# A change to a kernel

A Trainium2 kernel in raw Bass. Each change is traced through the code before it is run; then its result is given, and at the end why.

## The inputs

From the reference program:

~~~python
kernel_name = 'mk_hybrid_d1_jaxref_r8_8fa387'
~~~

The reference program's inputs, by name, type and shape:

~~~text
L0_attn_a_x: float32 [32, 256, 128]
L0_attn_a_Wq: float32 [128, 128]
L0_attn_a_bq: float32 [128]
L0_attn_a_Wk: float32 [128, 128]
L0_attn_a_bk: float32 [128]
L0_attn_a_Wv: float32 [128, 128]
L0_attn_a_bv: float32 [128]
L0_attn_a_Wa: float32 [128, 1]
L0_attn_a_ba: float32 [1]
L0_attn_a_Wb: float32 [128, 1]
L0_attn_a_bb: float32 [1]
L0_attn_a_Wg: float32 [128, 128]
L0_attn_a_bg: float32 [128]
L0_attn_a_Wo: float32 [128, 128]
L0_attn_a_bo: float32 [128]
L0_attn_b_W_in: float32 [128, 772]
L0_attn_b_conv_w: float32 [512, 4]
L0_attn_b_conv_b: float32 [512]
L0_attn_b_dt_bias: float32 [4]
L0_attn_b_A_log: float32 [4]
L0_attn_b_D: float32 [4]
L0_attn_b_norm_w: float32 [256]
L0_attn_b_W_out: float32 [256, 128]
L0_ffn_w_gate: int32 [384, 128]
L0_ffn_w_up: int32 [384, 128]
L0_ffn_w_down: int32 [128, 384]
~~~

## The kernel

This version passes the check below. Parts that the changes do not touch are left out, as marked.

~~~python
import concourse.bass as bass
from concourse import mybir
from contextlib import ExitStack
BATCH, SEQ, DIM = 32, 256, 128
HIDDEN = 384
HEADS, HEAD_DIM, STATE = 4, 64, 128
INNER = HEADS * HEAD_DIM
TAPS = 4
CHUNK = 32
PROJ = 2 * INNER + 2 * STATE + HEADS
P = 128
TILES = BATCH * SEQ // P
GROUP_TILES = 4
GROUP = GROUP_TILES * P
STREAMS = 2
PAIRS = TILES // (GROUP_TILES * STREAMS)
PAIR_COLS = STREAMS * GROUP
# ... lines 18 to 20 left out
FF_BLOCKS = HIDDEN // P
# ... lines 22 to 39 left out
def build(nc, x_in, Wq, bq, Wk, bk, Wv, bv, Wa, ba, Wb, bb, Wg, bg, Wo, bo,
          W_in, conv_w, conv_b, dt_bias, A_log, D_skip, norm_w, W_out,
          w_gate, w_up, w_down, tables, out):
    f32, f16, i32 = mybir.dt.float32, mybir.dt.float16, mybir.dt.int32
    ALU, ACT, AX = mybir.AluOpType, mybir.ActivationFunctionType, mybir.AxisListType
    ds = bass.ds
    ctx = ExitStack()
    with ctx:
        def sb(name, shape, dt=f32):
            return ctx.enter_context(nc.sbuf_tensor(name, shape, dt))
        def sem(name):
            return ctx.enter_context(nc.semaphore(name))
        def upto(n, u):
            return STREAMS * n + u + 1
        paced = []
        def pace(name):
            paced.append(sem(name))
            return paced[-1]
        x_all = sb("x_all", [P, TILES * DIM])
# ... lines 59 to 72 left out
        wout_sb = sb("wout_sb", [P, INNER_BLOCKS, DIM])
        wout_raw = sb("wout_raw", [P, INNER_BLOCKS, DIM])
# ... lines 75 to 80 left out
        aexp_row = sb("aexp_row", [P, HEADS])
        aneg_row = sb("aneg_row", [P, HEADS])
        ff_int = sb("ff_int", [P, 3, HIDDEN], i32)
        ff_raw = sb("ff_raw", [P, 3, HIDDEN])
# ... lines 85 to 91 stand in the diff
        stats = [sb(f"stats{u}", [P, GROUP_TILES, 6]) for u in U]
        mv = [sb(f"mv{u}", [P, GROUP_TILES, 2]) for u in U]
# ... lines 94 to 105 stand in the diff
        ARENA = 20 * GROUP + 64
        arena = [sb(f"arena{u}", [P, ARENA]) for u in U]
        def carver():
            at = [0]
            def carve(cols):
                a, at[0] = at[0], at[0] + cols
                assert at[0] <= ARENA, at[0]
                return [arena[u][:, a:a + cols] for u in U]
            return carve
        carve = carver()
        kb, ksq, kn, kT = carve(GROUP), carve(GROUP), carve(GROUP), carve(GROUP)
        vtok, qT, gT, xb = carve(GROUP), carve(GROUP), carve(GROUP), carve(GROUP)
        gam, LT, PT = carve(BATCHES * TRI), carve(BATCHES * TRI), carve(BATCHES * TRI)
        Tm, Rm, WT, og = carve(GROUP), carve(GROUP), carve(GROUP), carve(GROUP)
# ... lines 120 to 123 left out
        xbc = [carve(GROUP) for _ in range(CONV_BLOCKS)]
        siluz = [carve(GROUP) for _ in range(INNER_BLOCKS)]
# ... lines 126 to 129 left out
        yT = [carve(GROUP) for _ in range(INNER_BLOCKS)]
        ysq = [carve(GROUP) for _ in range(INNER_BLOCKS)]
# ... lines 132 to 139 left out
        bank = [[ctx.enter_context(nc.psum_tensor(f"bank{u}_{k}", [P, GROUP], f32)) for k in range(4)]
                for u in U]
        first_x_in, second_x_in, rest_x_in, x_out = (sem(n) for n in ("first_x_in", "second_x_in", "rest_x_in", "x_out"))
        tables_in, attn_in, later_in = sem("tables_in"), sem("attn_in"), sem("later_in")
# ... lines 144 to 151 stand in the diff
                              "w0_mm", "corr_mm", "WT_mm", "PT_mm", "OT_mm", "y_mm"))
        kb_done, v_done, ablog_done, ab_done, q_done, g_done, ksq_done, kss_done, kmax_done, kinv_done, kn_done, kT_done = (
            pace(n) for n in ("kb_done", "v_done", "ablog_done", "ab_done", "q_done", "g_done", "ksq_done", "kss_done",
                              "kmax_done", "kinv_done", "kn_done", "kT_done"))
        gam_done, LTraw_done, LT_done, w0_done, v1_done, WT_done, PT_done, og_done, xb_done = (
            pace(n) for n in ("gam_done", "LTraw_done", "LT_done", "w0_done", "v1_done",
                              "WT_done", "PT_done", "og_done", "xb_done"))
# ... lines 159 to 173 stand in the diff
            sem(n) for n in ("dt_mm", "e_done", "decay_done", "decay1_done", "dAT_mm", "back_mm")]
        ATTN_DMAS = 14
        LATER_DMAS = 8 + CONV_BLOCKS + INNER_BLOCKS + HEADS
        def tile4(ap):
            return ap.rearrange("p (t c) -> p t c", t=GROUP_TILES)
        def cols(k):
            return slice(k * P, (k + 1) * P)
# ... lines 181 to 192 left out
        def nth(n):
            return n + 1
        def taps_upto(i, r, s):
            return TAPS_ALL * i + 2 * (TAPS - 1) * (r // 2) + 2 * (s - 1) + r % 2 + 1
        def x_parts(run, i, u):
            return nth(run * (PAIRS + 1 - u) + i + 1)
        def group_cols(pair, u):
            return ds(pair * PAIR_COLS + u * GROUP, GROUP)
# ... lines 201 to 208 left out
        def _(sp):
            x_tok = x_in.rearrange("b (c p) d -> p (b c) d", p=P)
            x_sb = x_all[:, :].rearrange("p (n d) -> p n d", d=DIM)
            step = GROUP_TILES * STREAMS
            for u in U:
# ... lines 214 to 216 left out
            def load(dst, src, loaded):
                sp.dma_start(dst, src).then_inc(loaded, 16)
# ... lines 219 to 225 left out
            for dst, src in ((bab_row[:, 0:1], ba), (bab_row[:, 1:2], bb), (bk_row[:, :], bk), (bv_row[:, :], bv)):
                load(dst, row(src), attn_in)
# ... lines 228 to 237 left out
            load(ff_int[:, 0, :].rearrange("p (k d) -> p k d", d=DIM), w_gate.rearrange("(k p) d -> p k d", p=P), later_in)
            load(ff_int[:, 1, :].rearrange("p (k d) -> p k d", d=DIM), w_up.rearrange("(k p) d -> p k d", p=P), later_in)
# ... lines 240 to 254 left out
            for k in range(PAIRS):
                for u in U:
                    sp.wait_ge(x_done, upto((PHASES - 1) * PAIRS + k + 1, u))
# ... lines 258 to 261 left out
        def _(pool):
# ... lines 263 to 265 left out
            nc.gpsimd.memset(dstep[:, :], 0.0).then_inc(consts_set, 1)
            pool.wait_ge(consts_set, 4)
            def ln_rstd(k, u):
# ... lines 269 to 274 stand in the diff
                    pool.wait_ge(rest_x_in, 16 * (PAIRS - 2))
                    pool.wait_ge(second_x_in, 16)
                    pool.wait_ge(first_x_in, 16 * STREAMS)
                    pool.wait_ge(xb_done, upto(ib, v))
                    pool.wait_ge(x_done, upto(ib, v))
                    nc.gpsimd.tensor_tensor(tile4(xb[v]), tile4(x_all[:, group_cols(ib, v)]),
                                            bo_row[:, :].unsqueeze(1).broadcast_to([P, GROUP_TILES, P]),
                                            ALU.add).then_inc(xb_done, 1)
                if iu is not None:
                    ln_rstd(iu + 1, u)
                if jf is not None:
# ... lines 286 to 294 left out
            for u in U:
                ln_rstd(0, u)
# ... lines 297 to 299 left out
            with pool.Fori(0, PAIRS - 1) as i:
                attention_half(1, i, 0, i, i + 1)
                attention_half(0, i + 1, 1, i, i + 1)
# ... lines 303 to 320 stand in the diff
                    for h in range(HEADS):
                        pool.wait_ge(hgam_done[u], nth(HEADS * iu + h + 1))
                        pool.wait_ge(cb_done[u], nth(BATCHES * (iu + 1)))
                        pool.wait_ge(hy_mm[u], nth(HEADS * iu + (h - 1 if h >= 2 else 0)))
                        nc.gpsimd.tensor_tensor(score[h % 2][u], cb[u], hgam[h % 2][u], ALU.mult).then_inc(score_done[u], 1)
                    for r in range(INNER_BLOCKS):
                        pool.wait_ge(ydt_done[u], nth(INNER_BLOCKS * iu + r + 1))
                        pool.wait_ge(sz_done[u], nth(INNER_BLOCKS * (iu + 1)))
                        nc.gpsimd.tensor_tensor(yT[r][u], yT[r][u], siluz[r][u], ALU.mult).then_inc(yT_done[u], 1)
                if v is not None:
                    ln_rstd(2 * PAIRS + jf + 1, v)
                if u is not None:
# ... lines 333 to 336 left out
            with pool.Fori(0, PAIRS - 1) as i:
# ... lines 338 to 340 left out
            ffn(1)
        @block.scalar
        def _(act):
# ... lines 344 to 349 stand in the diff
                                     ACT.Copy).then_inc(T_done[u], 1)
            def R_out(u, i, level):
                act.wait_ge(R_mm[u], nth(LEVELS * i + level + 1))
                if level == 0:
                    nc.scalar.activation(Rm[u], bank[u][0][:, :], ACT.Copy).then_inc(R_done[u], 1)
                elif level < LEVELS - 1:
                    nc.scalar.activation(halves(Rm[u], level, 1), halves(bank[u][0][:, :], level, 1),
                                         ACT.Copy).then_inc(R_done[u], 1)
                else:
                    nc.scalar.activation(halves(Rm[u], level, 1), packed(bank[u][0][:, 0:GROUP // 2], level),
                                         ACT.Copy).then_inc(R_done[u], 1)
            def attention_half(u, iu, v, ib, jf):
                inverse, end, begin = iu is not None, ib is not None, jf is not None
                if end:
                    act.wait_ge(w0_mm, upto(ib + 1, v))
                    nc.scalar.activation(w0tok[v], bank[v][3][:, 0:BATCHES * P], ACT.Copy).then_inc(w0_done, 1)
                if inverse:
                    R_out(u, iu, 0)
                if end:
                    act.wait_ge(WT_mm, upto(ib + 1, v))
                    nc.scalar.activation(WT[v], bank[v][1][:, :], ACT.Copy).then_inc(WT_done, 1)
# ... lines 371 to 388 left out
                if begin:
                    act.wait_ge(q_mm, upto(jf + 1, v))
                    act.wait_ge(PT_mm, upto(jf, v))
                    nc.scalar.activation(qT[v], bank[v][3][:, :], ACT.Identity, bias=bq_col[:, :]).then_inc(q_done, 1)
                if inverse:
                    R_out(u, iu, 3)
                if begin:
                    act.wait_ge(kT_mm, upto(jf + 1, v))
                    nc.scalar.activation(kT[v], bank[v][1][:, :], ACT.Copy).then_inc(kT_done, 1)
# ... lines 398 to 403 stand in the diff
                    nc.scalar.activation(gT[v], bank[v][1][:, :], ACT.Sigmoid, bias=bg_col[:, :]).then_inc(g_done, 1)
                if inverse:
# ... lines 406 to 411 stand in the diff
                                 ACT.Copy).then_inc(W_set[0], 1)
            for u in U:
                feature_major(0, u, 3)
# ... lines 415 to 418 left out
            nc.scalar.activation(ff_raw[:, :, :], ff_int[:, :, :], ACT.Copy).then_inc(ff_float, 1)
            with act.Fori(0, PAIRS - 1) as i:
                attention_half(1, i, 0, i, i + 1)
                attention_half(0, i + 1, 1, i, i + 1)
            attention_half(1, PAIRS - 1, 0, PAIRS - 1, None)
# ... lines 424 to 430 stand in the diff
                def high_x(k, i, u):
                    act.wait_ge(xnT_done, upto(k + 1, u))
                    nc.scalar.activation(xh[u][:, :], xnT[u][:, :], ACT.Copy).then_inc(xh_done[u], 1)
                def next_x(u, i):
                    k = (2 * run + 1) * PAIRS + i + 1
                    act.wait_ge(up_mm[u], nth(FF_BLOCKS * (i + 1 + PAIRS * run)))
                    feature_major(k, u, 0)
                    if u == 0 or not (isinstance(i, int) and i == PAIRS - 1):
                        high_x(k, i + 1, u)
                def ffn_half(u, i, prev):
                    n = FF_BLOCKS * (i + PAIRS * run)
                    def gate(j):
                        act.wait_ge(gate_mm[u], nth(n + j + 1))
# ... lines 444 to 461 stand in the diff
                with act.Fori(0, PAIRS - 1) as i:
                    ffn_half(1, i, i)
                    ffn_half(0, i + 1, i)
                ffn_half(1, PAIRS - 1, PAIRS - 1)
# ... lines 466 to 468 left out
            def space_half(u, iu, v, jf):
                end, begin = u is not None, v is not None
                def first_tap(r):
                    act.wait_ge(conv_mm[v], nth(CONV_BLOCKS * jf + r + 1))
                    act.wait_ge(ydt_done[v], nth(INNER_BLOCKS * jf))
                    nc.scalar.activation(xbc[r][v], bank[v][(0, 3, 1, 0)[r]][:, :], ACT.Identity,
                                         scale=convw_sb[:, r, TAPS - 1:TAPS],
                                         bias=convb_sb[:, r:r + 1]).then_inc(conv_init[v], 1)
# ... lines 477 to 479 left out
                def silu_z(r):
                    act.wait_ge(z_mm[v], nth(INNER_BLOCKS * jf + r + 1))
# ... lines 482 to 494 left out
                if begin and v == 0:
                    act.wait_ge(back_mm, nth(jf + 1))
                    act.wait_ge(habc_mm[0], nth(HEADS * jf))
                    act.wait_ge(decay1_done, nth(jf))
                    nc.scalar.activation(decay[:, :], bank[0][2][:, 0:ROWS], ACT.Exp).then_inc(decay_done, 1)
                elif begin:
                    act.wait_ge(decay_done, nth(jf + 1))
                    act.wait_ge(habc_mm[v], nth(HEADS * jf))
                    nc.scalar.activation(decay1[:, :], decay[:, DT:2 * DT], ACT.Copy).then_inc(decay1_done, 1)
# ... lines 504 to 508 left out
                    silu_x(1)
                    first_tap(3)
                    silu_z(0)
                if end:
# ... lines 513 to 518 stand in the diff
                    for b in range(BATCHES):
                        act.wait_ge(cb_mm[v], nth(BATCHES * jf + b + 1))
                        act.wait_ge(score_done[v], nth(HEADS * jf))
                        nc.scalar.activation(cb[v][:, b * TRI:(b + 1) * TRI], bank[v][1 + b][:, 0:TRI],
                                             ACT.Copy).then_inc(cb_done[v], 1)
            space_half(None, None, 0, 0)
            space_half(0, 0, 1, 0)
            with act.Fori(0, PAIRS - 1) as i:
# ... lines 527 to 531 left out
        def _(dve):
            def stats_of(k, u, pair, behind=1):
                if not isinstance(k, int) or k >= PAIRS:
                    dve.wait_ge(x_done, upto(k - behind, u))
                for t in range(GROUP_TILES):
                    last = nc.vector.bn_stats(stats[u][:, t, :], x_all[:, ds(pair * PAIR_COLS + u * GROUP + t * P, P)])
                last.then_inc(stats_done, 1)
                dve.wait_ge(stats_done, upto(k + 1, u))
                nc.vector.memset(carrier[u][:, :], 0.0)
# ... lines 541 to 559 stand in the diff
            dve.wait_ge(consts_set, 4)
            dve.wait_ge(attn_in, 16 * ATTN_DMAS)
            def per_tile(ap):
                return ap.unsqueeze(1).broadcast_to([P, GROUP_TILES, ap.shape[-1]])
            def masked(u, i, level):
                dve.wait_ge(Z_mm[u], nth(LEVELS * i + level + 1))
                dve.wait_ge(R_mm[u], nth(LEVELS * i))
                if level == 0:
                    nc.vector.tensor_tensor(tile4(Tm[u]), tile4(bank[u][1][:, :]), per_tile(masks[0]),
                                            ALU.mult).then_inc(W_done[u], 1)
                else:
                    n = 2 ** level
                    nc.vector.tensor_tensor(
                        halves(Wlev[level][u], level, 0).rearrange("p (t q) n -> p t q n", t=GROUP_TILES),
                        bank[u][1][:, 0:GROUP // 2].rearrange("p (t q n) -> p t q n", t=GROUP_TILES, n=n),
                        halves(masks[level], level, 0).unsqueeze(1).broadcast_to([P, GROUP_TILES, P // (2 * n), n]),
                        ALU.mult).then_inc(W_done[u], 1)
            def gated(dst, u, banks):
                for b in range(BATCHES):
                    for c in range(2):
                        last = nc.vector.scalar_tensor_tensor(
                            dst[u][:, strip(b, c)], bank[u][banks[b]][:, c * SEQ:c * SEQ + SEQ - c * P],
                            tile4(ab[u])[:, 2 * b + c, 1:2], gam[u][:, strip(b, c)], ALU.mult, ALU.mult)
                return last
            def attention_half(u, iu, v, ib, jf):
                inverse, end, begin = iu is not None, ib is not None, jf is not None
                if inverse:
                    masked(u, iu, 0)
                if end:
                    dve.wait_ge(corr_mm, upto(ib + 1, v))
                    second = tile4(vtok[v])[:, 1:GROUP_TILES:2, :]
                    nc.vector.tensor_tensor(second, second,
                                            bank[v][2][:, 0:BATCHES * P].rearrange("p (b c) -> p b c", c=P),
                                            ALU.subtract).then_inc(v1_done, 1)
                if inverse:
                    masked(u, iu, 1)
                    nxt = (iu + 1) % PAIRS
                    stats_of(iu + 1, u, nxt)
# ... lines 598 to 602 left out
                if begin:
                    dve.wait_ge(ab_mm, upto(jf + 1, v))
                    nc.vector.tensor_tensor(tile4(ablog[v]), tile4(bank[v][2][:, 0:2 * GROUP_TILES]),
                                            per_tile(bab_row[:, :]), ALU.add).then_inc(ablog_done, 1)
                    dve.wait_ge(k_mm, upto(jf + 1, v))
                    nc.vector.tensor_tensor(tile4(kb[v]), tile4(bank[v][0][:, :]), per_tile(bk_row[:, :]),
# ... lines 609 to 614 stand in the diff
                    nc.vector.tensor_tensor(tile4(vtok[v]), tile4(bank[v][1][:, :]), per_tile(bv_row[:, :]),
                                            ALU.add).then_inc(v_done, 1)
                    dve.wait_ge(ksq_done, upto(jf + 1, v))
                    nc.vector.tensor_reduce(kss[v], tile4(ksq[v]), AX.X, ALU.add).then_inc(kss_done, 1)
                    dve.wait_ge(kss_done, upto(jf + 1, v))
                    nc.vector.tensor_scalar(kss[v], kss[v], 1e-24, None, ALU.max).then_inc(kmax_done, 1)
                if end:
                    dve.wait_ge(OT_mm, upto(ib + 1, v))
                    dve.wait_ge(y_mm, upto(ib, v))
                    nc.vector.tensor_tensor(og[v], bank[v][2][:, :], gT[v], ALU.mult).then_inc(og_done, 1)
                if begin:
                    dve.wait_ge(kinv_done, upto(jf + 1, v))
                    dve.wait_ge(OT_mm, upto(jf, v))
                    nc.vector.tensor_tensor(tile4(kn[v]), tile4(kb[v]),
                                            kinv[v].unsqueeze(2).broadcast_to([P, GROUP_TILES, P]),
                                            ALU.mult).then_inc(kn_done, 1)
                if inverse:
                    masked(u, iu, 4)
                if begin:
                    dve.wait_ge(abc_mm, upto(jf + 1, v))
                    for b in range(BATCHES):
                        for c in range(2):
                            last = nc.vector.tensor_tensor_scan(
                                gam[v][:, strip(b, c)], bank[v][0][:, b * SEQ + c * P:(b + 1) * SEQ],
# ... lines 639 to 645 stand in the diff
                    dve.wait_ge(G_mm, upto(jf + 1, v))
                    dve.wait_ge(corr_mm, upto(jf, v))
                    gated(LT, v, (2, 3)).then_inc(LTraw_done, 1)
                if inverse:
                    masked(u, iu, 6)
                if end:
                    dve.wait_ge(y_mm, upto(ib + 1, v))
                    dve.wait_ge(xb_done, upto(ib + 1, v))
                    nc.vector.tensor_tensor(x_all[:, group_cols(ib, v)], bank[v][0][:, :], xb[v],
                                            ALU.add).then_inc(x_done, 1)
# ... lines 656 to 661 left out
            with dve.Fori(0, PAIRS - 1) as i:
# ... lines 663 to 669 left out
            nc.vector.scalar_tensor_tensor(widest[:, :], wmin[:, :], -1.0, wmax[:, :], ALU.mult, ALU.max).then_inc(widest_step, 1)
# ... lines 671 to 676 left out
            def ffn(run):
                phase = 2 * run + 1
                def low_x(i, u):
                    dve.wait_ge(xh_done[u], x_parts(run, i, u))
                    nc.vector.tensor_tensor(xl[u][:, :], xnT[u][:, :], xh[u][:, :], ALU.subtract).then_inc(xl_done[u], 1)
                def add_residual(u, i):
                    dve.wait_ge(down_mm, upto(i + PAIRS * run + 1, u))
                    nc.vector.scalar_tensor_tensor(x_all[:, group_cols(i, u)], bank[u][3][:, :], DEQUANT,
                                                   x_all[:, group_cols(i, u)], ALU.mult, ALU.add).then_inc(x_done, 1)
                def ffn_half(u, i, prev):
                    nxt = (i + 1) % PAIRS
                    k = phase * PAIRS + i + 1
                    n = FF_BLOCKS * (i + PAIRS * run)
                    def hidden(j):
                        dve.wait_ge(silu_done[u], nth(n + j + 1))
                        dve.wait_ge(up_mm[u], nth(n + j + 1))
                        dve.wait_ge(down_mm, upto(i + PAIRS * run, u))
# ... lines 694 to 714 stand in the diff
                    ffn_half(0, i + 1, i)
                ffn_half(1, PAIRS - 1, PAIRS - 1)
                add_residual(1, PAIRS - 1)
            ffn(0)
            dve.wait_ge(later_in, 16 * LATER_DMAS)
            for k in range(INNER_BLOCKS):
                nc.vector.tensor_scalar(wout_sb[:, k, :], wout_raw[:, k, :], normw_col[:, k:k + 1], None,
                                        ALU.mult).then_inc(prep_done, 1)
            dve.wait_ge(aexp_done, 1)
            nc.vector.tensor_scalar(aneg_row[:, :], aexp_row[:, :], -1.0, None, ALU.mult).then_inc(prep_done, 1)
            def add_residual(w, it):
                dve.wait_ge(out_mm, upto(it + 1, w))
                dve.wait_ge(rms_done, upto(it + 1, w))
                for t in range(GROUP_TILES):
                    xs = x_all[:, ds(it * PAIR_COLS + w * GROUP + t * P, P)]
                    last = nc.vector.scalar_tensor_tensor(xs, bank[w][1][:, cols(t)], rms[w][:, t:t + 1], xs,
                                                          ALU.mult, ALU.add)
                last.then_inc(x_done, 1)
            def space_half(u, iu, v, jf, ended):
                end, begin, pair_dt = u is not None, v is not None, v == 0
# ... lines 735 to 740 left out
                def taps(s, *blocks):
                    for q in blocks:
                        if s == 1:
                            dve.wait_ge(conv_init[v], nth(CONV_BLOCKS * jf + q + 1))
# ... lines 745 to 748 left out
                        nc.vector.scalar_tensor_tensor(acc, src, convw_sb[:, q, TAPS - 1 - s:TAPS - s], acc,
                                                       ALU.mult, ALU.add).then_inc(tap_done[v], 1)
                def head_decay(h):
                    dve.wait_ge(habc_mm[u], nth(HEADS * iu + h + 1))
                    dve.wait_ge(score_done[u], nth(HEADS * iu + (h - 1 if h >= 2 else 0)))
                    for b in range(BATCHES):
                        for c in range(2):
                            last = nc.vector.tensor_tensor_scan(
                                hgam[h % 2][u][:, strip(b, c)], bank[u][(3, 0)[h % 2]][:, b * SEQ + c * P:(b + 1) * SEQ],
                                eye_zero[:, 0:SEQ - c * P], 0.0, ALU.mult, ALU.add)
                    last.then_inc(hgam_done[u], 1)
                def skip(r):
                    dve.wait_ge(hy_mm[u], nth(HEADS * iu + 2 * r + 2))
# ... lines 762 to 764 left out
                    nc.vector.scalar_tensor_tensor(yT[r][u], xbc[r][u], skip_col[:, r:r + 1], bank[u][1 + r][:, :],
                                                   ALU.mult, ALU.add).then_inc(ydt_done[u], 1)
                def times_dt(r):
                    dve.wait_ge(xtok_mm[v], nth(INNER_BLOCKS * jf + r + 1))
                    dve.wait_ge(hy_mm[v], nth(HEADS * jf))
# ... lines 770 to 772 left out
                    nc.vector.tensor_tensor(
                        xt[v].rearrange(by_head, t=GROUP_TILES, h=HEADS)[:, :, 2 * r:2 * r + 2, :],
                        bank[v][(2, 3)[r]][:, :].rearrange(by_head, t=GROUP_TILES, h=2),
                        dt.unsqueeze(3).broadcast_to([P, GROUP_TILES, 2, HEAD_DIM]), ALU.mult).then_inc(xt_done[v], 1)
# ... lines 777 to 806 left out
                if pair_dt:
                    for c in SERIES:
                        prior()
                        step(nc.vector.scalar_tensor_tensor(acc_dt[:, :], acc_dt[:, :], c, w2_dt[:, :], ALU.add, ALU.mult))
                    prior()
                    step(nc.vector.scalar_tensor_tensor(acc_dt[:, :], acc_dt[:, :], 1.0, w_dt[:, :], ALU.add, ALU.mult))
                    step(nc.vector.tensor_scalar(relu_dt[:, :], z_dt[:, :], 0.0, None, ALU.max))
                    prior()
                    step(nc.vector.scalar_tensor_tensor(dt_dt[:, :], acc_dt[:, :], 2.0, relu_dt[:, :], ALU.mult, ALU.add))
                    prior()
                    step(nc.vector.tensor_tensor(
                        dA_dt[:, :].rearrange("p (t h) -> p t h", h=HEADS), dt_dt[:, :].rearrange("p (t h) -> p t h", h=HEADS),
                        aneg_row[:, :].unsqueeze(1).broadcast_to([P, STREAMS * GROUP_TILES, HEADS]), ALU.mult))
# ... lines 820 to 824 left out
                if pair_dt:
                    dve.wait_ge(dAT_mm, nth(jf + 1))
                    step(nc.vector.tensor_tensor_scan(csum[:, :], keep[0:ROWS, :], bank[0][2][0:ROWS, 0:P], 0.0,
                                                      ALU.mult, ALU.add))
# ... lines 829 to 832 left out
                    step(nc.vector.tensor_tensor(step_of_chunk[:, :, 1:CHUNK], of_chunk[:, :, 1:CHUNK],
                                                 of_chunk[:, :, 0:CHUNK - 1], ALU.subtract))
# ... lines 835 to 842 left out
                if end:
                    skip(1)
                if begin:
# ... lines 846 to 855 stand in the diff
                    dve.wait_ge(rms_done, upto(iu, u))
                    nc.vector.tensor_scalar(ms[u], bank[u][2][:, 0:GROUP_TILES], 1.0 / INNER, RMS_EPS,
                                            ALU.mult, ALU.add).then_inc(ms_done, 1)
# ... lines 859 to 862 left out
            with dve.Fori(0, PAIRS - 1) as i:
# ... lines 864 to 866 left out
            add_residual(1, PAIRS - 1)
            ffn(1)
        @block.tensor
        def _(pe):
            mm = nc.tensor.matmul
            def transposes(k, u, dst):
                pe.wait_ge(xn_done, upto(k + 1, u))
                for t in range(GROUP_TILES):
                    last = nc.tensor.transpose(bank[u][dst][:, cols(t)], xn[u][:, cols(t)], ident)
                last.then_inc(tr_done, 1)
            for s in paced:
                pe.sem_inc(s, STREAMS)
            for s in (*per_pair, *(s for pair in per_stream for s in pair)):
                pe.sem_inc(s, 1)
            pe.wait_ge(tables_in, 16)
            for u in U:
                transposes(0, u, 3)
            pe.wait_ge(attn_in, 16 * ATTN_DMAS)
            def Z_of(u, i, level):
# ... lines 886 to 888 left out
                elif level == 1:
                    pe.wait_ge(W_done[u], nth(LEVELS * i + 1))
                else:
                    pe.wait_ge(T_done[u], nth((LEVELS - 2) * i + level - 1))
                for t in range(GROUP_TILES):
                    if level == 0:
                        last = nc.tensor.transpose(bank[u][1][:, cols(t)], LT[u][:, diag(t)], ident)
                    else:
                        last = mm(packed(bank[u][1][:, half_cols(t)], level), LT[u][:, diag(t)],
                                  halves(Tm[u][:, cols(t)], level, 0), start=True, stop=True)
                last.then_inc(Z_mm[u], 1)
            def T_of(u, i, level):
                pe.wait_ge(W_done[u], nth(LEVELS * i + level + 1))
                pe.wait_ge(R_done[u], nth(LEVELS * i + level))
# ... lines 903 to 905 left out
                last.then_inc(T_mm[u], 1)
            def R_of(u, i, level):
                if level == 0:
                    pe.wait_ge(W_done[u], nth(LEVELS * i + 1))
                    pe.wait_ge(x_done, upto(i, u))
                elif level < LEVELS - 1:
                    pe.wait_ge(T_done[u], nth((LEVELS - 2) * i + level))
                else:
                    pe.wait_ge(W_done[u], nth(LEVELS * (i + 1)))
                    pe.wait_ge(R_done[u], nth(LEVELS * i + level))
# ... lines 916 to 921 left out
                last.then_inc(R_mm[u], 1)
            def attention_half(u, iu, v, ib, jf):
# ... lines 924 to 926 left out
                if end:
                    pe.wait_ge(R_done[v], nth(LEVELS * (ib + 1)))
# ... lines 929 to 962 left out
                if begin:
                    pe.wait_ge(xnT_done, upto(jf + 1, v))
# ... lines 965 to 978 left out
                if end:
# ... lines 980 to 982 left out
                    else:
                        pe.wait_ge(xnT_done, upto(ib + 2, v))
# ... lines 985 to 992 left out
                if begin:
                    mm(bank[v][3][:, :], wq_sb[:, :], xnT[v][:, :], start=True, stop=True).then_inc(q_mm, 1)
# ... lines 995 to 1011 left out
                if begin:
# ... lines 1013 to 1015 left out
                    for b in range(BATCHES):
                        for c in range(2):
                            last = mm(bank[v][2 + b][:, c * SEQ:c * SEQ + SEQ - c * P], kT[v][:, cols(2 * b + c)],
# ... lines 1019 to 1023 left out
                if begin:
                    mm(bank[v][1][:, :], wg_sb[:, :], xnT[v][:, :], start=True, stop=True).then_inc(g_mm, 1)
# ... lines 1026 to 1030 left out
                if end:
# ... lines 1032 to 1034 left out
                    for t in range(GROUP_TILES):
                        last = mm(bank[v][0][:, cols(t)], og[v][:, cols(t)], wo_sb[:, :], start=True, stop=True)
# ... lines 1037 to 1043 left out
            with pe.Fori(0, PAIRS - 1) as i:
# ... lines 1045 to 1048 left out
            for n in range(3):
                for k in range(FF_BLOCKS):
                    last = nc.tensor.transpose(bank[0][1 + n][:, cols(k)], ff_raw[:, n, cols(k)], ident)
                last.then_inc(ffT_mm, 1)
            pe.wait_ge(widest_step, 3)
            pe.wait_ge(x_done, upto(PAIRS, 0))
            nc.tensor.transpose(bank[0][0][:, 0:P], widest[:, 0:1].broadcast_to([P, P]), ident).then_inc(widest_mm, 1)
# ... lines 1056 to 1062 stand in the diff
                        if exact16:
# ... lines 1064 to 1096 stand in the diff
                with pe.Fori(0, PAIRS - 1) as i:
                    ffn_half(1, i, i)
                    ffn_half(0, i + 1, i)
                ffn_half(1, PAIRS - 1, PAIRS - 1)
                down(1, PAIRS - 1)
            def ffn(run):
                for u in U:
                    pe.wait_ge(x_done, upto((2 * run + 1) * PAIRS, u))
                fits = pe.value_load(narrow[0:1, 0:1], min_val=0, max_val=1)
                with pe.If(fits > 0):
                    ffn_of(run, True)
# ... lines 1108 to 1114 stand in the diff
            for u in U:
                pe.wait_ge(x_done, upto(2 * PAIRS, u))
            pe.wait_ge(prep_done, INNER_BLOCKS + 1)
            def space_half(u, iu, v, jf):
                end, begin, pair_dt = u is not None, v is not None, v == 0
                def conv(r):
                    mm(bank[v][(0, 3, 1, 0)[r]][:, :], win_sb[:, INNER + r * P:INNER + (r + 1) * P], xnT[v][:, :],
                       start=True, stop=True).then_inc(conv_mm[v], 1)
                def gate(r):
                    pe.wait_ge(tap_done[v], nth(taps_upto(jf, 1 + r, TAPS - 1)))
                    mm(bank[v][(3, 1)[r]][:, :], win_sb[:, cols(r)], xnT[v][:, :], start=True, stop=True).then_inc(z_mm[v], 1)
                def token_major(r):
# ... lines 1127 to 1129 left out
                    elif v == 0:
# ... lines 1131 to 1135 left out
                    last.then_inc(xtok_mm[v], 1)
                def spread_decay(w, it, h):
                    if w == 0:
                        pe.wait_ge(decay_done, nth(it + 1))
                    else:
                        pe.wait_ge(decay1_done, nth(it + 1))
                    if h == 0:
                        pe.wait_ge(xt_done[w], nth(INNER_BLOCKS * (it + 1)))
                    elif h == 1:
                        pe.wait_ge(xnT_done, upto(2 * PAIRS + it + 2, w))
                    else:
                        pe.wait_ge(hgam_done[w], nth(HEADS * it + h - 1))
# ... lines 1148 to 1152 left out
                    last.then_inc(habc_mm[w], 1)
                def head_output(h):
# ... lines 1155 to 1165 left out
                    last.then_inc(hy_mm[u], 1)
                if pair_dt:
                    pe.wait_ge(ms_done, upto(jf, 0))
                    for w in U:
                        pe.wait_ge(xnT_done, upto(2 * PAIRS + jf + 1, w))
# ... lines 1171 to 1177 left out
                if begin:
                    pe.wait_ge(xnT_done, upto(2 * PAIRS + jf + 1, v))
# ... lines 1180 to 1185 left out
                if begin:
                    pe.wait_ge(x_done, upto(2 * PAIRS + jf, v))
# ... lines 1188 to 1217 left out
                if begin:
# ... lines 1219 to 1222 left out
                    for b in range(BATCHES):
# ... lines 1224 to 1231 left out
                        last.then_inc(cb_mm[v], 1)
# ... lines 1233 to 1261 left out
~~~

## The check

Each version is built for the chip and then run in the instruction-level simulator with its race detector on. The run must end, and the outputs must be finite and agree with the reference within bounds. A version can fail by a data race, a semaphore race, a deadlock, NaN or inf, wrong values, a read of memory that it has not written, or a refusal by the build. The simulator fills memory that was never written with NaN and refuses most reads of bytes that still belong to an earlier tile.

## Change 1, to the kernel above

~~~diff
--- before.py
+++ after.py
@@ -85,7 +85,6 @@
         gateT, upT = sb("gateT", [P, HIDDEN]), sb("upT", [P, HIDDEN])
         downT = sb("downT", [P, FF_BLOCKS, DIM])
         gate16, up16 = sb("gate16", [P, HIDDEN], f16), sb("up16", [P, HIDDEN], f16)
-        down16 = sb("down16", [P, FF_BLOCKS, DIM], f16)
         wmax, wmin, widest, widest_all = (sb(n, [P, 1]) for n in ("wmax", "wmin", "widest", "widest_all"))
         narrow = sb("narrow", [P, 1], i32)
         U = range(STREAMS)
@@ -94,12 +93,12 @@
         carrier = [sb(f"carrier{u}", [P, 1]) for u in U]
         var_eps = [sb(f"var_eps{u}", [P, GROUP_TILES]) for u in U]
         rstd = [sb(f"rstd{u}", [P, GROUP_TILES]) for u in U]
+        shift = [sb(f"shift{u}", [P, GROUP_TILES]) for u in U]
         xn = [sb(f"xn{u}", [P, GROUP]) for u in U]
         xnT = [sb(f"xnT{u}", [P, GROUP]) for u in U]
         ff = [sb(f"ff{u}", [P, 2 * FF_BLOCKS, GROUP]) for u in U]
         silu_g = [ff[u][:, 0:FF_BLOCKS, :] for u in U]
         xh, xl = ([sb(f"{n}{u}", [P, GROUP], f16) for u in U] for n in ("xh", "xl"))
-        hh, hl = ([sb(f"{n}{u}", [P, FF_BLOCKS, GROUP], f16) for u in U] for n in ("hh", "hl"))
         hidT = [ff[u][:, FF_BLOCKS:, :] for u in U]
         assert LEVELS - 1 == 2 * FF_BLOCKS
         Wlev = [None] + [[ff[u][:, k, :] for u in U] for k in range(LEVELS - 1)]
@@ -144,8 +143,9 @@
         widest_step, widest_mm, narrow_set = sem("widest_step"), sem("widest_mm"), sem("narrow_set")
         consts_set, ff_float, ffT_mm, ffT_done, aexp_done, prep_done = (
             sem("consts_set"), sem("ff_float"), sem("ffT_mm"), sem("ffT_done"), sem("aexp_done"), sem("prep_done"))
-        stats_done, mv_done, var_done, rstd_done, xn_done, tr_done, xnT_done, x_done = (
-            pace(n) for n in ("stats_done", "mv_done", "var_done", "rstd_done", "xn_done", "tr_done", "xnT_done", "x_done"))
+        stats_done, mv_done, var_done, rstd_done, shift_done, xn_done, tr_done, xnT_done, x_done = (
+            pace(n) for n in ("stats_done", "mv_done", "var_done", "rstd_done", "shift_done", "xn_done", "tr_done",
+                              "xnT_done", "x_done"))
         down_mm = pace("down_mm")
         k_mm, v_mm, ab_mm, q_mm, g_mm, kT_mm, abc_mm, G_mm, w0_mm, corr_mm, WT_mm, PT_mm, OT_mm, y_mm = (
             pace(n) for n in ("k_mm", "v_mm", "ab_mm", "q_mm", "g_mm", "kT_mm", "abc_mm", "G_mm",
@@ -159,15 +159,15 @@
         ms_mm, out_mm, ms_done, rms_done = (pace(n) for n in ("ms_mm", "out_mm", "ms_done", "rms_done"))
         Z_mm, T_mm, R_mm, W_done, T_done, R_done = ([sem(f"{n}{u}") for u in U] for n in
                                                     ("Z_mm", "T_mm", "R_mm", "W_done", "T_done", "R_done"))
-        xh_done, xl_done, gate_mm, up_mm, silu_done, hid_done, hh_done, hl_done = ([sem(f"{n}{u}") for u in U] for n in (
-            "xh_done", "xl_done", "gate_mm", "up_mm", "silu_done", "hid_done", "hh_done", "hl_done"))
+        xh_done, xl_done, gate_mm, up_mm, silu_done, hid_done = ([sem(f"{n}{u}") for u in U] for n in (
+            "xh_done", "xl_done", "gate_mm", "up_mm", "silu_done", "hid_done"))
         conv_mm, z_mm, xtok_mm, cb_mm, habc_mm, hy_mm = ([sem(f"{n}{u}") for u in U] for n in (
             "conv_mm", "z_mm", "xtok_mm", "cb_mm", "habc_mm", "hy_mm"))
         conv_init, tap_done, xbc_done, sz_done, xt_done, cb_done = ([sem(f"{n}{u}") for u in U] for n in (
             "conv_init", "tap_done", "xbc_done", "sz_done", "xt_done", "cb_done"))
         hgam_done, score_done, ydt_done, yT_done, ysq_done = ([sem(f"{n}{u}") for u in U] for n in (
             "hgam_done", "score_done", "ydt_done", "yT_done", "ysq_done"))
-        per_stream = (xh_done, xl_done, gate_mm, up_mm, silu_done, hid_done, hh_done, hl_done, Z_mm, T_mm, R_mm, W_done, T_done, R_done, conv_mm, z_mm, xtok_mm, cb_mm, habc_mm, hy_mm, conv_init,
+        per_stream = (xh_done, xl_done, gate_mm, up_mm, silu_done, hid_done, Z_mm, T_mm, R_mm, W_done, T_done, R_done, conv_mm, z_mm, xtok_mm, cb_mm, habc_mm, hy_mm, conv_init,
                       tap_done, xbc_done, sz_done, xt_done, cb_done, hgam_done, score_done, ydt_done, yT_done, ysq_done)
         W_set, dt_step = [sem(f"W_set{u}") for u in U], sem("dt_step")
         per_pair = dt_mm, e_done, decay_done, decay1_done, dAT_mm, back_mm = [
@@ -269,6 +269,7 @@
                 pool.wait_ge(mv_done, upto(k + 1, u))
                 nc.gpsimd.tensor_tensor(var_eps[u][:, :], mv[u][:, :, 1], eps_cols[:, :], ALU.add).then_inc(var_done, 1)
                 pool.wait_ge(var_done, upto(k + 1, u))
+                pool.wait_ge(xn_done, upto(k, u))
                 nc.gpsimd.tensor_tensor(rstd[u][:, :], var_eps[u][:, :], half_neg[:, :], ALU.pow).then_inc(rstd_done, 1)
             def attention_half(u, iu, v, ib, jf):
                 if ib is not None:
@@ -303,18 +304,9 @@
             attention_half(1, PAIRS - 1, 0, PAIRS - 1, None)
             attention_half(None, None, 1, PAIRS - 1, None)
             def ffn(run):
-                def ffn_half(u, i, prev):
-                    n = FF_BLOCKS * (i + PAIRS * run)
-                    ln_rstd((2 * run + 1) * PAIRS + i + 1, u)
-                    for j in range(FF_BLOCKS):
-                        pool.wait_ge(hh_done[u], nth(n + j + 1))
-                        nc.gpsimd.tensor_tensor(hl[u][:, j, :], hidT[u][:, j, :], hh[u][:, j, :],
-                                                ALU.subtract).then_inc(hl_done[u], 1)
-                ffn_half(0, 0, None)
-                with pool.Fori(0, PAIRS - 1) as i:
-                    ffn_half(1, i, i)
-                    ffn_half(0, i + 1, i)
-                ffn_half(1, PAIRS - 1, PAIRS - 1)
+                for i in range(PAIRS):
+                    for u in U:
+                        ln_rstd((2 * run + 1) * PAIRS + i + 1, u)
             ffn(0)
             def space_half(u, iu, v, jf):
                 if u is not None:
@@ -344,6 +336,13 @@
             def feature_major(k, u, src):
                 act.wait_ge(tr_done, upto(k + 1, u))
                 nc.scalar.activation(xnT[u][:, :], bank[u][src][:, :], ACT.Copy).then_inc(xnT_done, 1)
+            def normalise(k, u, pair):
+                act.wait_ge(shift_done, upto(k + 1, u))
+                act.wait_ge(tr_done, upto(k, u))
+                for t in range(GROUP_TILES):
+                    last = nc.scalar.activation(xn[u][:, cols(t)], x_all[:, ds(pair * PAIR_COLS + u * GROUP + t * P, P)],
+                                                ACT.Identity, scale=rstd[u][:, t:t + 1], bias=shift[u][:, t:t + 1])
+                last.then_inc(xn_done, 1)
             def T_out(u, i, level):
                 act.wait_ge(T_mm[u], nth((LEVELS - 2) * i + level))
                 nc.scalar.activation(halves(Tm[u], level, 0), packed(bank[u][2][:, 0:GROUP // 2], level),
@@ -398,6 +397,7 @@
                 if inverse:
                     T_out(u, iu, 4)
                     R_out(u, iu, 4)
+                    normalise(iu + 1, u, (iu + 1) % PAIRS)
                 if begin:
                     act.wait_ge(g_mm, upto(jf + 1, v))
                     act.wait_ge(og_done, upto(jf, v))
@@ -406,6 +406,8 @@
                     T_out(u, iu, 5)
                     R_out(u, iu, 5)
                     R_out(u, iu, 6)
+            for u in U:
+                normalise(0, u, 0)
             act.wait_ge(tables_in, 16)
             nc.scalar.activation(ff[0][:, :, :].rearrange("p k (t c) -> p (k t) c", c=P),
                                  ident.unsqueeze(1).broadcast_to([P, 2 * FF_BLOCKS * GROUP_TILES, P]),
@@ -424,7 +426,7 @@
             for n, dst in enumerate((gateT[:, :], upT[:, :], downT[:, :, :].rearrange("p k d -> p (k d)"))):
                 act.wait_ge(ffT_mm, n + 1)
                 nc.scalar.activation(dst, bank[0][1 + n][:, 0:HIDDEN], ACT.Copy).then_inc(ffT_done, 1)
-            for n, dst in enumerate((gate16[:, :], up16[:, :], down16[:, :, :].rearrange("p k d -> p (k d)"))):
+            for n, dst in enumerate((gate16[:, :], up16[:, :])):
                 nc.scalar.activation(dst, bank[0][1 + n][:, 0:HIDDEN], ACT.Copy).then_inc(ffT_done, 1)
             attention_half(None, None, 1, PAIRS - 1, None)
             def ffn(run):
@@ -444,18 +446,12 @@
                         act.wait_ge(hid_done[u], nth(n))
                         nc.scalar.activation(silu_g[u][:, j, :], bank[u][(1, 3, 1)[j]][:, :], ACT.Silu,
                                              scale=DEQUANT).then_inc(silu_done[u], 1)
-                    def high_part(j):
-                        act.wait_ge(hid_done[u], nth(n + j + 1))
-                        act.wait_ge(down_mm, upto(i + PAIRS * run, u))
-                        nc.scalar.activation(hh[u][:, j, :], hidT[u][:, j, :], ACT.Copy).then_inc(hh_done[u], 1)
                     gate(0)
-                    gate(1)
                     if prev is not None:
                         next_x(1 - u, prev)
-                    high_part(0)
+                    gate(1)
+                    normalise((2 * run + 1) * PAIRS + i + 1, u, (i + 1) % PAIRS)
                     gate(2)
-                    high_part(1)
-                    high_part(2)
                 for u in U:
                     high_x((2 * run + 1) * PAIRS, 0, u)
                 ffn_half(0, 0, None)
@@ -513,6 +509,7 @@
                     square_y(1)
                 if begin:
                     silu_x(2)
+                    normalise(2 * PAIRS + jf + 1, v, (jf + 1) % PAIRS)
                     silu_x(3)
                     silu_z(1)
                     feature_major(2 * PAIRS + jf + 1, v, 0)
@@ -541,19 +538,15 @@
                 for t in range(GROUP_TILES):
                     last = nc.vector.bn_aggr(mv[u][:, t, :], stats[u][:, t, :])
                 last.then_inc(mv_done, 1)
-            def normalise(k, u, pair):
+            def shift_of(k, u):
                 dve.wait_ge(rstd_done, upto(k + 1, u))
-                dve.wait_ge(tr_done, upto(k, u))
-                for t in range(GROUP_TILES):
-                    last = nc.vector.tensor_scalar(xn[u][:, cols(t)],
-                                                   x_all[:, ds(pair * PAIR_COLS + u * GROUP + t * P, P)],
-                                                   mv[u][:, t, 0:1], rstd[u][:, t:t + 1], ALU.subtract, ALU.mult)
-                last.then_inc(xn_done, 1)
+                nc.vector.scalar_tensor_tensor(shift[u][:, :], mv[u][:, :, 0], -1.0, rstd[u][:, :],
+                                               ALU.mult, ALU.mult).then_inc(shift_done, 1)
             dve.wait_ge(first_x_in, 16 * STREAMS)
             for u in U:
                 stats_of(0, u, 0)
             for u in U:
-                normalise(0, u, 0)
+                shift_of(0, u)
             dve.wait_ge(tables_in, 16)
             nc.vector.tensor_copy(ff[1][:, :, :].rearrange("p k (t c) -> p (k t) c", c=P),
                                   ident.unsqueeze(1).broadcast_to([P, 2 * FF_BLOCKS * GROUP_TILES, P])).then_inc(W_set[1], 1)
@@ -609,6 +602,7 @@
                                             ALU.add).then_inc(kb_done, 1)
                 if inverse:
                     masked(u, iu, 3)
+                    shift_of(iu + 1, u)
                 if begin:
                     dve.wait_ge(v_mm, upto(jf + 1, v))
                     dve.wait_ge(WT_mm, upto(jf, v))
@@ -639,7 +633,6 @@
                                 eye_zero[:, 0:SEQ - c * P], 0.0, ALU.mult, ALU.add)
                     last.then_inc(gam_done, 1)
                 if inverse:
-                    normalise(iu + 1, u, nxt)
                     masked(u, iu, 5)
                 if begin:
                     dve.wait_ge(gam_done, upto(jf + 1, v))
@@ -694,21 +687,25 @@
                         nc.vector.scalar_tensor_tensor(hidT[u][:, j, :], bank[u][(2, 0, 2)[j]][:, :], DEQUANT,
                                                        silu_g[u][:, j, :], ALU.mult, ALU.mult).then_inc(hid_done[u], 1)
                     hidden(0)
-                    hidden(1)
-                    normalise(k, u, nxt)
                     if u == 0:
                         low_x(i, 1)
                     else:
                         low_x(i + 1, 0)
-                    hidden(2)
-                    if prev is not None:
-                        add_residual(1 - u, prev)
+                    hidden(1)
                     if u == 0:
                         stats_of(k, 1, nxt, PAIRS - 1)
                     elif not (isinstance(i, int) and i == PAIRS - 1):
                         stats_of(k + 1, 0, (i + 2) % PAIRS, PAIRS - 1)
+                    if prev is not None:
+                        add_residual(1 - u, prev)
+                    if u == 0:
+                        shift_of(k, 1)
+                    elif not (isinstance(i, int) and i == PAIRS - 1):
+                        shift_of(k + 1, 0)
+                    hidden(2)
+                low_x(0, 0)
                 stats_of(phase * PAIRS + 1, 0, 1, PAIRS - 1)
-                low_x(0, 0)
+                shift_of(phase * PAIRS + 1, 0)
                 ffn_half(0, 0, None)
                 with dve.Fori(0, PAIRS - 1) as i:
                     ffn_half(1, i, i)
@@ -846,10 +843,10 @@
                     nxt = (jf + 1) % PAIRS
                     stats_of(2 * PAIRS + jf + 1, v, nxt)
                     taps(1, 2, 3)
+                    shift_of(2 * PAIRS + jf + 1, v)
                     taps(2, 2, 3)
                     times_dt(0)
                     times_dt(1)
-                    normalise(2 * PAIRS + jf + 1, v, nxt)
                     taps(3, 2)
                 if end:
                     dve.wait_ge(ms_mm, upto(iu + 1, u))
@@ -1056,7 +1053,7 @@
             attention_half(None, None, 1, PAIRS - 1, None)
             def ffn_of(run, exact16):
                 phase = 2 * run + 1
-                def gate_up(u, i):
+                def gate_up(u, i, j):
                     it = phase * PAIRS + i
                     n = FF_BLOCKS * (i + PAIRS * run)
                     def project(to, wide, narrow16, j):
@@ -1064,33 +1061,30 @@
                             mm(to, narrow16[:, cols(j)], xh[u][:, :], start=True, stop=False)
                             return mm(to, narrow16[:, cols(j)], xl[u][:, :], start=False, stop=True)
                         return mm(to, wide[:, cols(j)], xnT[u][:, :], start=True, stop=True)
-                    pe.wait_ge(xl_done[u], x_parts(run, i, u))
-                    for j in range(FF_BLOCKS):
-                        if j == 0:
-                            pe.wait_ge(silu_done[u], nth(n))
-                            pe.wait_ge(hid_done[u], nth(n))
-                        elif j == 1:
-                            pe.wait_ge(x_done, upto(it, u))
-                        else:
-                            pe.wait_ge(silu_done[u], nth(n + 1))
-                            pe.wait_ge(hid_done[u], nth(n + 1))
-                        project(bank[u][(1, 3, 1)[j]][:, :], gateT, gate16, j).then_inc(gate_mm[u], 1)
-                        project(bank[u][(2, 0, 2)[j]][:, :], upT, up16, j).then_inc(up_mm[u], 1)
+                    if j == 0:
+                        pe.wait_ge(xl_done[u], x_parts(run, i, u))
+                        pe.wait_ge(silu_done[u], nth(n))
+                        pe.wait_ge(hid_done[u], nth(n))
+                    elif j == 1:
+                        pe.wait_ge(x_done, upto(it, u))
+                    else:
+                        pe.wait_ge(silu_done[u], nth(n + 1))
+                        pe.wait_ge(hid_done[u], nth(n + 1))
+                    project(bank[u][(1, 3, 1)[j]][:, :], gateT, gate16, j).then_inc(gate_mm[u], 1)
+                    project(bank[u][(2, 0, 2)[j]][:, :], upT, up16, j).then_inc(up_mm[u], 1)
                 def down(u, i):
-                    pe.wait_ge(hl_done[u], nth(FF_BLOCKS * (i + PAIRS * run + 1)))
+                    pe.wait_ge(hid_done[u], nth(FF_BLOCKS * (i + PAIRS * run + 1)))
                     for t in range(GROUP_TILES):
                         to = bank[u][3][:, cols(t)]
                         for j in range(FF_BLOCKS):
-                            if exact16:
-                                mm(to, hh[u][:, j, cols(t)], down16[:, j, :], start=(j == 0), stop=False)
-                                last = mm(to, hl[u][:, j, cols(t)], down16[:, j, :], start=False, stop=(j == FF_BLOCKS - 1))
-                            else:
-                                last = mm(to, hidT[u][:, j, cols(t)], downT[:, j, :], start=(j == 0), stop=(j == FF_BLOCKS - 1))
+                            last = mm(to, hidT[u][:, j, cols(t)], downT[:, j, :], start=(j == 0), stop=(j == FF_BLOCKS - 1))
                     last.then_inc(down_mm, 1)
                 def ffn_half(u, i, prev):
-                    gate_up(u, i)
+                    gate_up(u, i, 0)
+                    gate_up(u, i, 1)
                     if prev is not None:
                         down(1 - u, prev)
+                    gate_up(u, i, 2)
                     pe.wait_ge(hid_done[u], nth(FF_BLOCKS * (i + PAIRS * run) + 2))
                     transposes(phase * PAIRS + i + 1, u, 0)
                 ffn_half(0, 0, None)
@@ -1108,7 +1102,7 @@
                 with pe.Else():
                     ffn_of(run, False)
             pe.wait_ge(narrow_set, 1)
-            pe.wait_ge(ffT_done, 6)
+            pe.wait_ge(ffT_done, 5)
             pe.wait_ge(consts_set, 4)
             pe.wait_ge(later_in, 16 * LATER_DMAS)
             ffn(0)
~~~

### Trace

1. Hunks in order.
- `down16` goes; `shift{u}` [P,4] f32 comes; `hh`, `hl` go.
- Semaphore `shift_done` joins the paced set; `hh_done`, `hl_done` leave.
- Pool: `ln_rstd` gains `pool.wait_ge(xn_done, upto(k, u))`; its `ffn` becomes a static loop of `ln_rstd`.
- Scalar: gains `normalise` (reads `x_all`, `rstd`, `shift`; writes `xn`), called in the prologue, attention, space and ffn; loses the `down16` copy and `high_part`.
- Vector: `normalise` becomes `shift_of`; the ffn half is reordered.
- Tensor: `gate_up` is split by j; `down` reads `hidT` and `downT`; the `ffT_done` wait drops from 6 to 5.

2. Counts. TILES = 64 and PAIRS = 8. Each paced semaphore starts at 2, and `upto(n,u)` = 2n+u+1. Normalise (k,u) is increment 2k+u+1 on top of 2, so its completion value is `upto(k+1,u)`, and `upto(k,u)` names normalise (k-1,u). This requires the order (0,0),(0,1),(1,0),… on the issuing engine. Vector emits (0,0),(0,1) in the prologue, then iu+1 for u alternating. The ffn emits (9,0) before its halves, (9,1) in half (0,0), (10,0) in half (1,0), and so on to (16,1) in half (0,7); half (1,7) emits nothing by its `isinstance` test. Scalar emits (9,0),(9,1),… in halves (0,0),(1,0). Space uses 17 to 24 and the second ffn 25 to 32. Pool's `for i … for u` gives the same order. The counts agree.

3. Could the PE's initial `sem_inc` of a paced semaphore race with an early increment elsewhere? PE adds them in list order: `rstd_done`, `shift_done`, `xn_done`, `tr_done`. Pool's first rstd waits `xn_done` >= 1, which only PE's increment can supply at that point, and that lies behind `shift_done`'s. Vector's first `shift_done` increment follows that rstd. Scalar waits `tr_done` >= 1 before its first `xn_done` increment. These four are ordered.

4. Buffer reuse of the small tiles. `rstd` k is written by Pool after `xn_done` `upto(k,u)`, so Scalar has finished reading rstd k-1, and Vector's shift k-1 was finished before that. `shift` k is written after `rstd_done` `upto(k+1,u)`, which lies behind the same wait, so normalise k-1 has read the old shift. `mv` is rewritten by `stats_of(k+1,u)`, issued on Vector after `shift_of(k,u)`, which waited for Pool's rstd and hence Pool's read of `mv`. In the ffn, half (0,i) runs `stats_of(k,1)`, `shift_of(k,1)` and half (1,i) runs `stats_of(k+1,0)`, with (k,0) already shifted. The new Pool wait closes what the move opened.

5. `xn` is overwritten by Scalar after `tr_done` `upto(k,u)`: the transposes of k-1 are complete. Does Scalar read `x_all` before it is final? `shift_done` k comes after Vector's `bn_stats` of the same columns, themselves behind `x_done` or the input loads. Is `x_all` rewritten under Scalar? The next residual add for those columns depends on matmuls fed by `xnT`, from transposes waiting on `xn_done`. At k = 32 the wrap reads pair 0, which no later phase rewrites.

6. Moved stats. In the ffn `stats_of(k,1,nxt,PAIRS-1)` precedes `add_residual(1, prev)`. With phase 1, i = 3: k = 12, wait `x_done` `upto(5,1)`, meaning pair 4 of attention. At i = 7: k = 16, `upto(9,1)`, pair 0 of the ffn, added by Vector in half (0,1). In half (1,6), `stats_of(16,0)` needs `upto(9,0)`, added in half (1,0). Both were met long before.

7. Deadlock in an ffn middle trip, i = 3.
- PE half (0,3): gate 0 waits `xl_done[0]` part 3, made by Vector in half (1,2). Gate 1 waits `x_done` `upto(11,0)`, the residual (0,2), also Vector half (1,2). `down(1,2)` needs hid of (1,2), finished by `hidden(2)` in that half. Gate 2 needs silu 0 and hid 0. The transposes need hid 1 and `xn_done` (12,0).
- Scalar half (0,3): gate 0; `next_x(1,2)`, needing up (1,2) and transposes (11,1), both in PE half (1,2); gate 1; normalise (12,0), whose shift came from Vector half (1,2); gate 2.
- Vector half (0,3): hidden 0; `low_x(3,1)`, needing xh from that `next_x`; hidden 1; stats; residual (1,2) after `down(1,2)`; shift (12,1), needing Pool, which needs normalise (11,1), in Scalar half (1,2); hidden 2.
Each dependency points to an earlier half or an earlier place. Half (1,3) mirrors it: `low_x(4,0)` needs transposes (12,0) at the end of PE half (0,3), which wait only on hid 1 and normalise (12,0). The first trip has `low_x(0,0)` fed by `high_x` in Scalar's prologue, and shift (9,0) needs normalise (8,0) from attention. The last, `ffn_half(1,7)`, skips the stats. No cycle.

8. Attention: `shift_of(iu+1,u)` now follows `masked(u,iu,3)`. Pool's half does xb (behind `x_done` `upto(ib,v)`, the earlier pair) and then rstd; its new wait is normalise iu, a whole trip before. Scalar's normalise sits after `R_out(u,iu,4)`, past `masked` 3 and 4, and needs the earlier shift and, by `tr_done` `upto(k,u)`, the transposes of k-1. No cycle there.

9. Space: Scalar's normalise follows `silu_x(2)`. Judged by its name, that needs block 2's taps, the last of which, `taps(3, 2)`, now comes after `times_dt(1)` with no normalise in front of it. The shift is issued earlier, after `taps(1,2,3)`. Pool's rstd follows its yT products, needing `skip(1)`, already issued on Vector. The silu wait and PE's transposes there are left out; formerly `xn_done` already came after `times_dt(1)`, so `xtok` cannot lie behind the transposes.

10. PSUM banks in the ffn. Gate 2 writes banks 1 and 2 after `silu_done`, `hid_done` n+1. `down` writes bank 3 after hid n+3, which implies silu 1 read it. Transposes write bank 0 after hid n+2; the next gate 1 reaches bank 0 behind gate 0's `xl_done`, hence behind the `feature_major` read. Bank 3 there waits `x_done`, the residual's read. Clean.

11. Removed blocks. `down` now waits `hid_done` `nth(FF_BLOCKS * (i + PAIRS * run + 1))`, the actual producer of `hidT`, and `hidden` still waits `down_mm` before rewriting it. fp32 `hidT` with `downT` was the `Else` path already, so the values are at least as exact. `ffT_done` gets 3+2 = 5 increments, matching. No printed line still names `hh`, `hl` or `down16`.

12. Legality. The Trainium skill's ScalarE page allows scale and bias as `[128,1]` per-partition pointer operands, computing func(scale·x + bias). With bias = −mean·rstd this is the same normalisation, all in fp32 SBUF. `shift_of` takes `mv[:, :, 0]` and `rstd`, both [P,4] tensors from partition 0 and so in one quadrant, which the VectorE page asks for.

13. Weighing: no fault followed. The riskiest new access is Scalar's read of `rstd` while Pool makes the next; `pool.wait_ge(xn_done, upto(k, u))` closes it. The remaining doubt is the left-out space lines and register-indexed `x_all` on Scalar. The forecast is a pass.

Verdict before the run: it passes the check (chance of passing: 86 in 100).

### Result

The version passed the check. It also gave the right result on a Trainium2 chip.

## Why change 1 passed

A near version deadlocked:

~~~text
DeadlockException: Deadlock detected!
simulate(): machine quiescent with 6 timeline(s) still parked — deadlock:
  Core 0: DVE waits for ACT, ACT waits for PE, PE waits for DVE.
  The program has branches, so an instruction said to be still to come may never run.
  Core 0: DVE is stuck at I-3055 (EventSemaphore, just before kernel.py:687): silu_done0 (Sem185) is 25 and must be >= 26. ACT I-1488 (Activation, kernel.py:447) would add 1, but comes 1 instruction after I-1487, where ACT is stuck; 5 more instructions would add to it.
[cut]
~~~

From that version to this one:

~~~diff
--- before.py
+++ after.py
@@ -690,5 +690,5 @@
                     if u == 0:
                         low_x(i, 1)
-                    elif not (isinstance(i, int) and i == PAIRS - 1):
+                    else:
                         low_x(i + 1, 0)
                     hidden(1)
~~~

The easiest place to break is the FFN handoff of `xh` and `xl`, where Scalar, Vector and Tensor must agree on how many parts each run makes, since the semaphores carry over from run 0 to run 1. Stream 0 has nine parts per run. `high_x` runs once before the halves. `if u == 0 or not (isinstance(i, int) and i == PAIRS - 1)` then lets `next_x(0, 7)` make the ninth. `x_parts` counts `run * (PAIRS + 1 - u)`, so its base for run 1 is 9. Vector keeps step with `low_x(0, 0)` plus `else: low_x(i + 1, 0)` in all eight stream-1 halves, the last one included. `xl_done[0]` starts at 1 and reaches 10 after run 0. In run 1, gate 0's `pe.wait_ge(xl_done[u], x_parts(run, i, u))` needs 11, and `low_x(0, 0)` supplies it.

The near version skipped the last call. The count was then 9 after run 0 and only 10 in run 1. Its message fits: `silu_done0` is 25 (1 + 24, the end of run 0) and 26 is wanted. That is the first `hidden(0)` of run 1. Vector waits for Scalar, Scalar waits for Tensor's gate, and Tensor waits for Vector. By the count above that wait is gate 0's on `xl_done[0]`; the printed part of the message does not name the semaphore. The deciding rule comes from the code: producers and `x_parts` must agree per run, even for a part that no matmul uses.

The trace in hindsight. The forecast was right. Steps 2 and 7 decided it: the shift and normalise counts, and the trip i = 3 with no cycle. Step 7 followed one trip of run 0 in full, touched on the first and, for the last half, noted only that it "skips the stats". It never counted `xl_done` across the two runs (9 parts each for stream 0, 8 for stream 1), which is the place where the near version broke. Step 9 rested on a name and left-out lines. Step 13's doubt about register-indexed `x_all` on Scalar and the left-out space lines is settled by the pass, and on the chip by the right result there.

To carry over. When a pipelined half that runs in more than one pass is reordered, count each handoff semaphore over a whole pass and into the next pass's first wait. A last call whose data go unused may still supply a needed increment.
